# A change to a kernel

A Trainium2 kernel in raw Bass. Each change is traced through the code before it is run; then its result is given, and at the end why.

## The inputs

From the reference program:

~~~python
kernel_name = 'mk_xattn_ffn_d1_seqx_r4_b57ee9'
~~~

The reference program's inputs, by name, type and shape:

~~~text
x: float32 [32, 256, 256]
ctx_1024: float32 [32, 256, 256]
fside_Bx1xSxS2_0: float32 [32, 1, 256, 256]
L0_xattn_Wq: float32 [1024, 256]
L0_xattn_Wk: float32 [1024, 256]
L0_xattn_Wv: float32 [1024, 256]
L0_xattn_Wo: float32 [256, 1024]
L0_ffn_input_ids: int32 [2, 128]
L0_ffn_gate_w: float32 [16, 256]
L0_ffn_gate_b: float32 [16]
L0_ffn_w13: float32 [16, 256, 256]
L0_ffn_w2: float32 [16, 256, 128]
L0_ffn_w13_s: float32 [256, 256]
L0_ffn_w2_s: float32 [256, 128]
~~~

## The kernel

This version passes the check below. Parts that the changes do not touch are left out, as marked.

~~~python
from contextlib import ExitStack
import concourse.bass as bass
from concourse import mybir
F32 = mybir.dt.float32
F32R = mybir.dt.float32r
U32 = mybir.dt.uint32
I32 = mybir.dt.int32
BF16 = mybir.dt.bfloat16
ALU = mybir.AluOpType
ACT = mybir.ActivationFunctionType
AXX = mybir.AxisListType.X
P = 128
EPS = 1e-5
TOPK = 4
ROUTE_SCALE = 2.5
BIG = 3.0e38
DMA = 16
# ... lines 18 to 20 left out
BATCH_TOKENS = 256
BATCH_TILES = BATCH_TOKENS // P
GROUP_BATCHES = (26, 6)
GROUPS = len(GROUP_BATCHES)
GROUP_START = [sum(GROUP_BATCHES[:g]) for g in range(GROUPS + 1)]
EARLY = GROUP_START[-1] - 1
SET_BATCHES = 2
SET_TILES = SET_BATCHES * BATCH_TILES
SETS = GROUP_START[-1] // SET_BATCHES
GROUP_SETS = [n // SET_BATCHES for n in GROUP_BATCHES]
FIRST_SET = [start // SET_BATCHES for start in GROUP_START]
EARLY_SETS = SETS - 2
CLEAR_ROWS = 2 * P
def group_of(s):
    return sum(s >= start for start in FIRST_SET[1:GROUPS])
def units_filled(s):
    rows = (s - FIRST_SET[group_of(s)] + 1) * SET_BATCHES * BATCH_TOKENS * TOPK
    return ((rows + N_EXPERTS * (P - 1)) // P + 1) // 2
PAIRS_OF = [units_filled(FIRST_SET[g + 1] - 1) for g in range(GROUPS)]
TABLE_COLUMNS = [-(-2 * pairs // P) for pairs in PAIRS_OF]
# ... lines 41 to 47 left out
        self.sem, self.count = sem, 0
# ... lines 49 to 54 left out
class Ring:
# ... lines 56 to 58 left out
        self.size = size
    def tile(self, n):
        return self.tiles[n % self.size]
    def sem(self, n):
        return self.sems[n % self.size]
    def wait(self, eng, n):
        eng.wait_ge(self.sem(n), DMA * (n // self.size + 1))
def f32(ap):
    return ap.bitcast(F32)
def split_products(eng, out, left, right, first=True, last=True):
    eng.matmul(out, left[0], right[0], start=first, stop=False)
    eng.matmul(out, left[0], right[1], start=False, stop=False)
    return eng.matmul(out, left[1], right[0], start=False, stop=last)
class Shared:
    def __init__(self, ctx, nc, B, S, D, n_exp):
        def sb(name, shape, dt=F32):
            return ctx.enter_context(nc.sbuf_tensor(name, shape, dt))
        def sem(name):
            return ctx.enter_context(nc.semaphore(name))
        self.ident = sb("ident", [P, P])
# ... lines 79 to 84 stand in the diff
        self.ended = sb("ended", [P, sum(TABLE_COLUMNS)], I32)
        self.tri, self.ones = sb("tri", [P, P], BF16), sb("ones", [P, P], BF16)
        self.tile_at = sb("tile_at", [P, max(TABLE_COLUMNS)])
        self.warm = sb("warm", [P, 1])
        self.s_tri, self.s_warm = sem("s_tri"), sem("s_warm")
        self.s_scat = [[sem(f"s_scat{g}_{i}") for i in range(2)] for g in range(GROUPS)]
        self.s_xnout = [sem(f"s_xnout{i}") for i in range(2)]
# ... lines 92 to 94 left out
        at = -(-nc.sbuf_base // 32) * 32
# ... lines 96 to 110 left out
        self.sw2 = [w[:, 0, 512:512 + D] for w in self.wv]
        self.s_sw, self.s_swhi, self.s_swlo = (sem(n) for n in ("s_sw", "s_swhi", "s_swlo"))
        self.s_first_rows = [sem(f"s_first_rows{n}") for n in range(3)]
        self.s_rows_out = [sem(f"s_rows_out{i}") for i in range(4)]
# ... lines 115 to 120 stand in the diff
        again = [n for n in range(len(self.raw)) if n >= len(self.wv) and n not in (6, 7)]
        return e if e < len(self.raw) else again[e - len(self.raw)]
# ... lines 123 to 125 left out
    def load_weights(self, sp, e, w13T, w2T):
        first, second = self.raw_weights(e)
        sp.dma_start(first, w13T[e].rearrange("(k p) n -> p k n", p=P)).then_inc(self.s_weights[e], DMA)
# ... lines 129 to 134 stand in the diff
        eng.wait_ge(self.s_zero[s % 2], DMA * sum(self.clears_of(n) for n in range(s % 2, s + 1, 2)))
    def scattered_here(self, eng, b):
        g = sum(b >= start for start in GROUP_START[1:GROUPS])
        turns = (b - GROUP_START[g]) // 2 + 1
        eng.wait_ge(self.s_scat[g][b % 2], BATCH_TILES * TOPK * DMA * turns)
class Router:
    LEAD = N_EXPERTS // 2
    def __init__(self, ctx, nc, shared):
        def sb(what, shape, dt=F32):
            return ctx.enter_context(nc.sbuf_tensor("r_" + what, shape, dt))
        def sem(what):
            return ctx.enter_context(nc.semaphore("r_" + what))
        self.shared = shared
# ... lines 148 to 162 left out
        self.gap, self.kept = sb("gap", [P, N_EXPERTS]), sb("kept", [P, N_EXPERTS])
# ... lines 164 to 169 left out
        self.s_weight, self.s_ended, self.s_slot = sem("weight"), sem("ended"), sem("slot")
# ... lines 171 to 194 left out
        elif k in (3, 4):
# ... lines 196 to 198 left out
        elif k in (5, 6):
# ... lines 200 to 246 left out
    def place(self, eng, chain, s, k):
        opens = s in FIRST_SET
        rank, count = self.pos[s % 2][:, 0:SET_TILES, :], self.pos[s % 2][:, SET_TILES, :]
        ends, room, following = self.ends[:, s, :], self.room[:, :], self.following[:, :]
        fresh, gap, kept, within = self.fresh[:, :], self.gap[:, :], self.kept[:, :], self.within[:, :, :]
# ... lines 252 to 302 left out
        elif k in (14, 15, 16):
# ... lines 304 to 323 left out
    def tabulate(self, dve, g, k):
# ... lines 325 to 327 left out
        count, turn, back = (a[:, :] for a in self.passed)
        q, part = divmod(k, 5)
        at = sum(TABLE_COLUMNS[:g]) + q
# ... lines 331 to 348 left out
    shared.attention_operands = operands
def emit_attention(nc, shared, block, ident_dram, gate_wT, gate_b, iota, x, ctxT, mask, wqT, wkT, wvT, woT, x2, w13_sT, w2_sT, w13T, w2T):
    B, S, D = x.shape
    INNER = wqT.shape[1]
    DH = 64
    H = INNER // DH
    NT = S // P
    NK = D // P
    NP = H // 2
    NE = INNER // P
    G = B * H
# ... lines 360 to 364 left out
    V_STEPS = (12 - H, 13 - H, 4, 5)
    WO_STEPS = (15, H + 1, H + 7, H + 9)
    BN2_STEPS, AG2_STEP, XN2_STEPS, XN_OUT_STEP, RT_STEP, LG_STEP, LT_STEP = (7, 11), 12, (13, 15), 4, 3, 6, 8
    END_STEPS = 2
    router = shared.router
# ... lines 370 to 396 left out
    shared.scattered_before = scattered
    assert len(scatter_at) == scattered * BATCH_TILES * TOPK and len(reload_at) == scattered and max(scatter_at) < G
    TABLE_AT = RANKS_AT[FIRST_SET[1] - 1] + PLACED + 3
    SHARED_STEP = G - H + V_STEPS[-1] + 3
# ... lines 401 to 403 left out
    with ExitStack() as ctx:
        def sb(name, shape, dt=F32):
            return ctx.enter_context(nc.sbuf_tensor(name, shape, dt))
        def sem(name):
            return ctx.enter_context(nc.semaphore(name))
        def pair_of(name, shape):
            return sb(name + "_hi", shape, F32R), sb(name + "_lo", shape, F32R)
# ... lines 411 to 432 left out
        def x_tile(name, shape, dt):
            return {"x_in0": shared.rows.tile(3), "x_in1": shared.rows.tile(4)}.get(name) or sb(name, shape, dt)
        x_in = Ring(x_tile, sem, "x_in", 4, [P, NT, D], F32)
        c_in = Ring(sb, sem, "c_in", 2, [P, NK, S], F32)
        m_in = Ring(sb, sem, "m_in", 2, [P, NT, S], F32)
        s_x2out = shared.s_rows_out
        assert len(s_x2out) == x_in.size
        xn = shared.rows.tile(2)
# ... lines 441 to 467 left out
        xn2 = shared.rows.tiles[:2]
        xrT = pair_of("xrT", [P, NK, S])
# ... lines 470 to 477 left out
        s_bn2, s_agg2, s_veps2, s_rstd2, s_xn2 = (sem(n) for n in ("s_bn2", "s_agg2", "s_veps2", "s_rstd2", "s_xn2"))
# ... lines 479 to 488 left out
        s_pj, s_hi, s_pjfree = sem("s_pj"), sem("s_hi"), sem("s_pjfree")
        s_S, s_T, s_PV = sem("s_S"), sem("s_T"), sem("s_PV")
        s_max, s_exp, s_rinv, s_norm = sem("s_max"), sem("s_exp"), sem("s_rinv"), sem("s_norm")
        s_pthi, s_ptlo, s_atthi, s_attlo = sem("s_pthi"), sem("s_ptlo"), sem("s_atthi"), sem("s_attlo")
        s_bn, s_agg, s_veps, s_rstd, s_xn = sem("s_bn"), sem("s_agg"), sem("s_veps"), sem("s_rstd"), sem("s_xn")
        s_chi, s_clo = sem("s_chi"), sem("s_clo")
        uses, number = {}, {}
# ... lines 496 to 541 left out
        assert len(V_STEPS) == 2 * NT == len(WO_STEPS)
        def qk_buf(pair):
            return pair % QK_RING
        def half(a):
            return slice(a * DH, (a + 1) * DH)
        def stacked_here(eng, pair, a):
            eng.wait_ge(s_qkst[pair % 2][a], 2 * DMA * (pair // 2 + 1))
        shared.banks_read = [(s_pjfree, max(n for n in number.values() if n % 2 == i) + 1) for i in range(2)]
        shared.finished = [(s_pj, len(number)), (shared.s_warm, 1), (router.s_weight, SETS - 1), (s_attlo, G // 2)]
        @block.sync
        def _(sp):
            def load_x(n):
                if n < B:
                    if n >= x_in.size:
                        sp.wait_ge(s_x2out[n % x_in.size], DMA * (n // x_in.size))
                        sp.wait_ge(s_xn2, NT * (min(n - x_in.size, EARLY - 1) + 1))
                    sp.dma_start(x_in.tile(n)[:, :, :], x[n].rearrange("(p t) d -> p t d", p=P)).then_inc(x_in.sem(n), DMA)
            def load_context(n):
                if n < B:
                    if n >= c_in.size:
                        sp.wait_ge(s_clo, n - c_in.size + 1)
                    elif n:
                        sp.wait_ge(s_wlo, ways.index(c_in.tile(n)) + 1)
# ... lines 565 to 580 left out
            def stack(pair):
                src, to = qk_sp[qk_buf(pair)], qk_st[pair % 2]
# ... lines 583 to 585 left out
                for a in range(2):
                    if pair >= 2:
                        sp.wait_ge(s_S, 2 * (pair - 2) + a + 1)
                    sp.dma_start(f32(to[half(a), a, :, :]), f32(src[half(a), K_HI:Q_LO, :])).then_inc(s_qkst[pair % 2][a], DMA)
                    sp.dma_start(f32(to[half(1 - a), a, 0:2, :]), f32(src[half(a), K_HI:Q_LO + 1:Q_LO, :])).then_inc(
                        s_qkst[pair % 2][a], DMA)
            def store(b):
                sp.wait_ge(s_pjfree, number[("wo", b, WO_LAST)] + 1)
                sp.dma_start(x2[b].rearrange("(p t) d -> p t d", p=P), x_in.tile(b)[:, :, :]).then_inc(
                    s_x2out[b % x_in.size], DMA)
            def clear_sorted(s, n):
# ... lines 597 to 600 left out
                to = shared.sorted_rows[group_of(s)].rearrange("(c p r) d -> c p r d", p=DH, r=CLEAR_ROWS // DH)
                zeros = f32(qk_st[0][half(1), 0, K_LO, :])
                sp.dma_start(to[n], zeros.unsqueeze(1).broadcast_to([DH, CLEAR_ROWS // DH, D])).then_inc(shared.s_zero[s % 2], DMA)
            def store_normed(b):
# ... lines 605 to 610 stand in the diff
                    shared.scattered_here(sp, b - sv.size)
                sp.dma_start(sv.tile(b)[:, :, :], shared.xn_rows[b].rearrange("(p t) d -> p t d", p=P)).then_inc(sv.sem(b), DMA)
# ... lines 613 to 622 left out
            sp.wait_ge(s_wlo, ways.index(x_in.tile(1)) + 1)
# ... lines 624 to 629 left out
            for g in steps:
# ... lines 631 to 640 left out
                if g == WO_FROM + W_O - W_V:
                    sp.wait_ge(s_olo, W_O - W_V)
# ... lines 643 to 648 stand in the diff
                    sp.wait_ge(s_clo, B)
                    for m, source in ((0, w13_sT.rearrange("(k p) n -> p k n", p=P)), (1, w2_sT)):
# ... lines 651 to 663 stand in the diff
                        shared.load_weights(sp, n, w13T, w2T)
                if 0 <= g - WEIGHTS_STEP < 4:
                    sp.wait_ge(s_pj, number[("q", B * NP - 1)] + 1)
# ... lines 667 to 675 left out
        def _(pool):
# ... lines 677 to 769 left out
        def _(pe):
# ... lines 771 to 840 left out
            def scores(g):
                pair, a = divmod(g, 2)
# ... lines 843 to 846 left out
                for t in range(NT):
                    at = slice(t * P, (t + 1) * P)
# ... lines 849 to 860 left out
            def values(g):
                pair, a = divmod(g, 2)
# ... lines 863 to 891 left out
        def _(act):
# ... lines 893 to 895 left out
            def hi_part(what):
# ... lines 897 to 899 left out
                act.wait_ge(s_pj, number[what] + 1)
                ps = pj[number[what] % 2]
                if kind == "xT":
                    if n >= 2:
                        act.wait_ge(s_pj, number[("q", (n - 1) * NP - 1)] + 1)
                    last = act.activation(xnT[n % 2][0][:, :, :], ps[:, :].rearrange("p (k s) -> p k s", k=NK), ACT.Copy)
# ... lines 906 to 911 stand in the diff
                    if n and t == 0:
# ... lines 913 to 922 left out
            for g in steps:
# ... lines 924 to 938 left out
                if 0 <= n < G:
                    pair, a = divmod(n, 2)
# ... lines 941 to 955 left out
                if 0 <= n < G and n % 2:
                    pair = n // 2
# ... lines 958 to 978 left out
        def _(dve):
# ... lines 980 to 1006 left out
            def lo_part(what):
                kind, n = what[0], what[1]
                ps = pj[number[what] % 2]
                if kind == "lg":
                    dve.wait_ge(s_pj, number[what] + 1)
                    turn, at = divmod(n, SET_BATCHES)
# ... lines 1013 to 1019 left out
                if kind == "lt":
                    dve.wait_ge(s_pj, number[what] + 1)
                    tiles = min(SET_BATCHES, EARLY - n * SET_BATCHES) * NT
                    dve.reduce_sum(router.sc[n % 2][:, 0:tiles, :],
                                   ps[:, 0:tiles * 2 * N_EXPERTS].rearrange("p (t i e) -> p t e i", t=tiles, i=2), AXX).then_inc(s_pjfree, 1)
                    return
                if kind == "rk":
                    dve.wait_ge(s_pj, number[what] + 1)
                    router.keep_ranks(dve, n, ps).then_inc(s_pjfree, 1)
                    return
                if kind == "wo":
                    dve.wait_ge(s_pj, number[what] + 1)
                    half_at, t = divmod(what[2], NT)
                    if half_at:
                        dve.wait_ge(s_pjfree, number[("wo", n, t)] + 1)
                    xt = x_in.tile(n)[:, t, :]
                    last = dve.tensor_tensor(xt, ps[:, 0:D], xt, ALU.add)
                    last.then_inc(s_pjfree, 1)
                    return
# ... lines 1039 to 1044 stand in the diff
                    hi, lo = xnT[n % 2]
                    last = dve.tensor_tensor(lo[:, :, :], ps[:, :].rearrange("p (k s) -> p k s", k=NK), f32(hi[:, :, :]), ALU.subtract)
                elif kind == "v":
                    half_at, t = divmod(what[2], NT)
                    j = half_at * NP // 2
                    hi, lo = (V[:, t, j:j + NP // 2, at, :] for at in (slice(0, 4, 3), slice(1, 3)))
# ... lines 1051 to 1055 left out
                last.then_inc(s_pjfree, 1)
# ... lines 1057 to 1072 left out
            for g in steps:
# ... lines 1074 to 1091 left out
                if 0 <= n < G:
                    pair, a = divmod(n, 2)
# ... lines 1094 to 1145 left out
def emit_experts(nc, shared, block, x2, w13T, w2T, out):
    B, S, D = x2.shape
    N_EXP = w13T.shape[0]
    INTER = w2T.shape[1]
    NT, NK = S // P, D // P
    H1 = 2 * INTER
    LAST = B - 1
    router = shared.router
    assert B == GROUP_START[-1] and N_EXP == N_EXPERTS and S == BATCH_TOKENS and EARLY == LAST
    PARKED, LATE_AT = [0, 1, 2, LAST], 8
    units = [("dense", b) for b in PARKED if b != LAST]
    first_c = [sum(PAIRS_OF[:g]) for g in range(GROUPS + 1)]
# ... lines 1158 to 1170 left out
    at_dense = {u[1]: i for i, u in enumerate(units) if u[0] == "dense"}
    at_sorted = {first_c[u[1]] + u[2]: i for i, u in enumerate(units) if u[0] == "sorted"}
    in_turn = [u[1] for u in units if u[0] == "dense"]
    turn_of = {b: m for m, b in enumerate(in_turn)}
    before_last = [b for b in in_turn if b != LAST]
    SPLIT_STEPS = 12
    CHOOSE_AT = SPLIT_STEPS - 1
    LATE_RANKS = {SETS - 2: 0, SETS - 1: CHOOSE_AT + 9}
    LATE_PLACES, POOL_PLACES = 3, 2
    LATE_STEPS = -(-router.PLACE_STEPS // LATE_PLACES)
    POOL_STEPS = -(-router.PLACE_STEPS // POOL_PLACES)
    TABLE_AT = LATE_RANKS[SETS - 1] + LATE_STEPS + 1
    scattered = shared.scattered_before
    BATCH_STEPS, SCATTER_FROM = 4, 10
    scatter_at, fetch_at, at = {}, {}, SCATTER_FROM
    for b in range(scattered, B):
        if b // SET_BATCHES in LATE_RANKS:
            at = max(at, LATE_RANKS[b // SET_BATCHES] + (LATE_STEPS if b // SET_BATCHES == SETS - 1 else POOL_STEPS) + 2)
# ... lines 1189 to 1210 left out
        i, first, last = at_dense[b], gather_of[b * NT], gather_of[b * NT + 1]
# ... lines 1212 to 1220 left out
    for n, (load, store, kind, b) in enumerate(uses):
# ... lines 1222 to 1224 left out
    NACC, LATER, IN_BLOCKS = 12, 3, 4
# ... lines 1226 to 1235 left out
    def is_a(kind, i):
        return 0 <= i < U and units[i][0] == kind
    def is_last(i):
        return is_a("dense", i) and units[i][1] == LAST
    def works(i):
# ... lines 1241 to 1246 stand in the diff
        return ap.rearrange("(p t) d -> p t d", p=P)
    def quad_tiles(c):
        return slice(c % 2 * NT, (c % 2 + 1) * NT)
    with ExitStack() as ctx:
        def sb(name, shape, dt=F32):
            return ctx.enter_context(nc.sbuf_tensor(name, shape, dt))
        def sem(name):
            return ctx.enter_context(nc.semaphore(name))
        def pair_of(name, shape):
            return sb(name + "_hi", shape, F32R), sb(name + "_lo", shape, F32R)
        sorted_rows = shared.sorted_rows
        expert_rows = [nc.dram_tensor(f"expert_rows{g}", [2 * PAIRS_OF[g] * P, D], F32, kind="Internal").ap()
                       for g in range(GROUPS)]
        w13 = pair_of("w13", [P, N_EXP, NK, H1])
# ... lines 1261 to 1270 stand in the diff
        acc_of, acc_turn = [], []
        free_at = {n: LATER_FROM if n >= NACC - LATER else SPLIT_STEPS + 1 if n < IN_BLOCKS else n - NACC - 100 for n in range(NACC)}
        for load, store, kind, b in uses:
            n = min((n for n in range(NACC) if free_at[n] <= load), key=lambda n: free_at[n])
            acc_turn.append(acc_of.count(n))
            acc_of.append(n)
            free_at[n] = store
# ... lines 1278 to 1288 stand in the diff
        gate_act = [sb(f"gate_act{n}", [P, NT, INTER]) for n in range(2)] + [shared.gate_third]
        NXT, NGA = len(xT), len(gate_act)
# ... lines 1291 to 1294 left out
        raw_in = {n: max(e for e in range(N_EXP) if shared.raw_slot(e) == len(shared.wv) + n) for n in range(len(blocks))}
        ys = [blocks[YS_BLOCK + n].rearrange("p (t d) -> p t d", d=D) for n in range(NYS)]
        s_yst = [sem(f"e_yst{n}") for n in range(NYS)]
# ... lines 1298 to 1305 stand in the diff
        stored = DMA * B // len(shared.s_rows_out)
        loaded_before = [0, 0, 3 * DMA, 2 * DMA] + [0] * (OWN - 2) + [DMA] + [DMA * len(range(scattered + n, LAST, 2)) for n in range(2)]
        stored_before = [0, 0, stored, DMA] + [0] * (OWN - 2) + [stored] * LATER
        assert len(acc) == NACC and LATER_FROM > LATE_AT
# ... lines 1310 to 1314 left out
        pG = [ctx.enter_context(nc.psum_tensor(f"epG{n}", [P, NT, H1], F32)) for n in range(2)]
        pH = ctx.enter_context(nc.psum_tensor("epH", [P, 512], F32))
        pY = [ctx.enter_context(nc.psum_tensor(f"epY{n}", [P, NT, D], F32)) for n in range(2)]
        pR = ctx.enter_context(nc.psum_tensor("epR", [P, 512], F32))
# ... lines 1319 to 1322 left out
        s_T, s_xhi, s_xlo = sem("e_T"), sem("e_xhi"), sem("e_xlo")
        s_GU, s_act, s_lg, s_hid = sem("e_GU"), sem("e_act"), sem("e_lg"), sem("e_hid")
# ... lines 1325 to 1365 left out
        def attention_done(eng):
            for what, count in shared.finished:
                eng.wait_ge(what, count)
# ... lines 1369 to 1372 left out
        def _(sp):
# ... lines 1374 to 1377 left out
            def load_last():
                sp.wait_ge(shared.s_rows_out[LAST % 4], DMA * (LAST // 4 + 1))
                sp.dma_start(x_last[:, :, :], rows_of(x2[LAST])).then_inc(s_xlast, DMA)
            def xn_stored(b):
# ... lines 1382 to 1393 stand in the diff
                    sp.wait_ge(s_w13lo, N_EXP)
                    sp.wait_ge(s_w2lo, N_EXP)
# ... lines 1396 to 1404 stand in the diff
                if summed is not None:
# ... lines 1406 to 1408 left out
                sp.dma_start(acc[acc_of[use]][:, :, :], rows_of(x2[b])).then_inc(s_accin[acc_of[use]], DMA)
            def store_acc(use):
# ... lines 1411 to 1415 left out
                sp.dma_start(rows_of(out[b] if kind == SUM else x2[b]), acc[acc_of[use]][:, :, :]).then_inc(s_accout[acc_of[use]], DMA)
            def load_sorted(i):
                g, k = units[i][1:]
                c = sorted_number(i)
                if k == 0:
                    for b in (GROUP_START[g + 1] - 2, GROUP_START[g + 1] - 1):
# ... lines 1422 to 1428 stand in the diff
                c = sorted_number(i)
                q = c // 2
                sp.wait_ge(s_ysp, c + 1)
                sp.dma_start(rows_of(expert_rows[g][(k - 1) * S:(k + 1) * S, :]), ys[q % NYS][:, :, :]).then_inc(s_yst[q % NYS], DMA)
            def load_to_scatter(b):
                n = b - scattered
                if n >= 2:
# ... lines 1436 to 1441 stand in the diff
                sp.wait_ge(router.s_ended, g + 1)
                for q in range(TABLE_COLUMNS[g]):
                    n, at = min(P, 2 * PAIRS_OF[g] - q * P), 2 * first_c[g] + q * P
                    column = sum(TABLE_COLUMNS[:g]) + q
# ... lines 1446 to 1454 stand in the diff
                    load_weights(e, held)
                if i == TABLE_AT + 1:
                    spread_experts(1)
                if is_a("sorted", i + 6) and sorted_number(i + 6) % 2 == 0:
# ... lines 1459 to 1467 left out
            for n in range(NACC):
                sp.wait_ge(s_accout[n], stored_before[n] + DMA * acc_of.count(n))
        @block.gpsimd
        def _(pool):
# ... lines 1472 to 1485 left out
            def scatter(b, t, j):
# ... lines 1487 to 1496 left out
                rows = xn_last if b == LAST else to_scatter[n % 2]
# ... lines 1498 to 1516 left out
            for i in STEPS:
# ... lines 1518 to 1521 left out
                at = i - LATE_RANKS[SETS - 2] - 1
# ... lines 1523 to 1534 left out
        def _(pe):
            def transposed(i):
                u = units[i]
# ... lines 1538 to 1553 stand in the diff
                    pe.wait_ge(*shared.banks_read[w])
                for t in range(NT):
                    for k in range(NK):
                        last = pe.transpose(pT[w % 2][:, k, t * P:(t + 1) * P], rows[:, t, k * P:(k + 1) * P], shared.ident[:, :])
                last.then_inc(s_T, 1)
# ... lines 1559 to 1565 stand in the diff
                    if i == 0:
                        pe.wait_ge(shared.s_swlo, 1)
# ... lines 1568 to 1580 stand in the diff
                    if k2 == 0:
                        pe.wait_ge(s_et[g], DMA * TABLE_COLUMNS[g])
                    if g == 0 and NT * k2 < N_EXP:
                        pe.wait_ge(s_w13lo, NT * (k2 + 1))
                    if k2 % 2 == 0:
                        _, values = nc.values_load_multi_w_load_instructions(
                            expert_of[0:1, 2 * (first_c[g] + k2):2 * (first_c[g] + k2) + 4], engines=[pe.engine], min_val=0, max_val=N_EXP - 1,
                            skip_runtime_bounds_check_because="held below the number of experts")
                        for n2 in range(4):
                            experts[g, 2 * k2 + n2] = values[n2]
# ... lines 1591 to 1597 stand in the diff
                w = worked(i)
                pe.wait_ge(s_hid, w + 1)
                earlier = [n for n in range(i) if is_sorted(n) and hidden_at(n) is hidden_at(i)]
                if earlier:
                    pe.wait_ge(s_hlo, worked(earlier[-1]) + 1)
# ... lines 1603 to 1607 left out
            def down(i):
# ... lines 1609 to 1618 left out
                for t in range(NT):
                    if u[0] == "dense":
                        right = list(sw2)
                    else:
                        right = [w2e[:, bass.ds(experts[u[1], 2 * u[2] + t], 1), :] for w2e in w2]
                    last = split_products(pe, pY[w % 2][:, t, :], [a[:, t, :] for a in hT[w % NHT]], right, True, True)
# ... lines 1625 to 1631 stand in the diff
                if is_sorted(i - 2):
                    hidden_T(i - 2)
                if works(i - 4):
                    down(i - 4)
                for s, at in LATE_RANKS.items():
                    if i == at:
                        router.ranks(pe, s, pR).then_inc(s_rank, 1)
        @block.scalar
        def _(act):
            ATTENTION_INPUT_FROM = 6
            def weight_hi(e):
                shared.weights_here(act, e)
                if e == ATTENTION_INPUT_FROM:
                    for n in range(4):
                        act.wait_ge(shared.s_rows_out[n], DMA * (B // 4))
# ... lines 1647 to 1656 stand in the diff
            def gate_silu(i):
                w = worked(i)
                act.wait_ge(s_GU, w + 1)
                activated_free(act, i)
                act.activation(gate_act[w % NGA][:, :, :], gate_part(i), ACT.Silu).then_inc(s_act, 1)
            def keep_logits(i):
                w = worked(i)
                act.wait_ge(s_GU, w + 1)
                act.activation(router.sc[SET % 2][:, NT:2 * NT, :], pR[:, 0:NT * N_EXP].rearrange("p (t e) -> p t e", t=NT), ACT.Copy).then_inc(s_lg, 1)
# ... lines 1666 to 1671 left out
            def evict(i):
# ... lines 1673 to 1678 left out
                    act.wait_ge(s_w13lo, raw_in[YS_BLOCK + q] + 1)
                    act.wait_ge(s_w2lo, raw_in[YS_BLOCK + q] + 1)
# ... lines 1681 to 1686 stand in the diff
                last.then_inc(s_norm, 1)
            attention_done(act)
# ... lines 1689 to 1695 stand in the diff
                if works(i):
                    if is_last(i):
                        keep_logits(i)
                    gate_silu(i)
                if works(i - 2):
# ... lines 1701 to 1707 left out
        def _(dve):
# ... lines 1709 to 1724 left out
                dve.tensor_scalar(veps[:, :], mv[:, :, 1], EPS, None, ALU.add).then_inc(s_norm, 1)
            def shift():
# ... lines 1727 to 1733 stand in the diff
                hi, lo = xT[w % NXT]
                dve.tensor_tensor(lo[:, :, :], pT[w % 2][:, :, :], f32(hi[:, :, :]), ALU.subtract).then_inc(s_xlo, 1)
            def hidden(i):
                w = worked(i)
# ... lines 1738 to 1745 left out
            def add_shared(i):
# ... lines 1747 to 1751 left out
                to = acc[acc_of[use]]
                dve.tensor_tensor(to[:, :, :], pY[w % 2][:, :, :], to[:, :, :], ALU.add).then_inc(s_yde, 1)
            def combine(n, part):
# ... lines 1755 to 1768 left out
                if t == 0:
                    acc_here(dve, use)
                    dve.wait_ge(router.s_weight, b // SET_BATCHES + 1)
# ... lines 1772 to 1779 left out
            for i in STEPS:
                if is_a("dense", i - 5):
                    b = units[i - 5][1]
                    if joins[b]:
                        for n in range(b * NT, (b + 1) * NT):
                            if gather_of[n] + COMBINE < i:
                                dve.wait_ge(s_cadd, n + 1)
# ... lines 1787 to 1793 stand in the diff
                for e in weights_at.get(i, ()):
                    weight_lo(e)
                if works(i):
                    hidden(i)
                if works(i - 2):
# ... lines 1799 to 1804 left out
                for turn, (s, at) in enumerate(LATE_RANKS.items()):
                    if i == at:
                        dve.wait_ge(s_rank, turn + 1)
                        router.keep_ranks(dve, s, pR).then_inc(s_placed, 1)
# ... lines 1809 to 1819 left out
def program(nc, ins, out):
    B, S, D = ins["x"].shape
    n_exp = ins["gate_wT"].shape[1]
    x2 = nc.dram_tensor("x_plus_attention", [B, S, D], F32, kind="Internal").ap()
    comb = nc.dram_tensor("combination_weights", [B, n_exp, S], F32, kind="Internal").ap()
    with ExitStack() as ctx:
        shared = Shared(ctx, nc, B, S, D, n_exp)
# ... lines 1827 to 1829 left out
def kernel(**inputs):
# ... lines 1831 to 1848 left out
    ins = {n: nc.dram_tensor(f"in_{n}", a.shape, mybir.dt.from_np(a.dtype), kind="ExternalInput").ap()
# ... lines 1850 to 1854 left out
~~~

## The check

Each version is built for the chip and then run in the instruction-level simulator with its race detector on. The run must end, and the outputs must be finite and agree with the reference within bounds. A version can fail by a data race, a semaphore race, a deadlock, NaN or inf, wrong values, a read of memory that it has not written, or a refusal by the build. The simulator fills memory that was never written with NaN and refuses most reads of bytes that still belong to an earlier tile. The race detector takes semaphore waits and drains, with what follows from them, as order. Queue order serves between TensorE's matmuls and transposes, except in the row-tile case below; on another engine it does not order a compute instruction's write after an earlier compute instruction's read, whatever the distance. It also counts as data races, when nothing orders them, two engines on one PSUM bank and 32-partition quadrant, reads included; two matmuls from different row tiles of one tiling mode into one bank and quadrant; and two Pool instructions in which different Q7 cores both read or both write the same 16 partitions, the cores being counted from each operand's start partition. A wait on an engine's compute instruction covers its earlier compute instructions. Most reads of SBUF or PSUM bytes last written under another tensor's name are refused, padding included.

## Change 1, to the kernel above

~~~diff
--- before.py
+++ after.py
@@ -79,6 +79,7 @@
         self.gate = sb("gate", [P, D // P, n_exp])
         self.gate_b = sb("gate_b", [P, n_exp])
         self.iota = sb("iota", [P, n_exp])
+        rows_at = -(-nc.sbuf_base // 32) * 32
         self.rows = Ring(sb, sem, "rows", 5, [P, S // P, D], F32)
         self.slot = sb("slot", [P, B * S // P, TOPK], U32)
         self.weight = sb("weight", [P, B * S // P, TOPK])
@@ -115,6 +116,9 @@
         self.s_zero = [sem(f"s_zero{n}") for n in range(2)]
         self.sorted_rows = [nc.dram_tensor(f"sorted_rows{g}", [2 * PAIRS_OF[g] * P, D], F32, kind="Internal").ap()
                             for g in range(GROUPS)]
+        self.turned_rows = [nc.dram_tensor(f"turned_rows{part}", [EARLY, P, D // P, S], F32, kind="Internal").ap() for part in ("_hi", "_lo")]
+        self.s_turnout = sem("s_turnout")
+        self.turned_in = [nc.alloc_sbuf_tensor_at(f"turned_in{n}", [P, D // P, S], F32R, offset=rows_at + n * 4 * S // P * D)[:, :, :] for n in range(5)]
         self.xn_rows = nc.dram_tensor("xn_rows", [EARLY, S, D], F32, kind="Internal").ap()
         self.router = Router(ctx, nc, self)
     def raw_slot(self, e):
@@ -129,6 +133,10 @@
         sp.dma_start(second, w2T[e]).then_inc(self.s_weights[e], DMA)
     def weights_here(self, eng, e):
         eng.wait_ge(self.s_weights[e], 3 * DMA)
+    def load_turned(self, sp, b, part, to, sem):
+        if part == 0:
+            sp.wait_ge(self.s_turnout, 2 * DMA * (b + 1))
+        sp.dma_start(to, self.turned_rows[part][b]).then_inc(sem, DMA)
     def clears_of(self, s):
         return units_filled(s) - (0 if s in FIRST_SET else units_filled(s - 1))
     def cleared_here(self, eng, s):
@@ -605,6 +613,10 @@
                 sp.wait_ge(s_xn2, NT * (b + 1))
                 sp.dma_start(shared.xn_rows[b].rearrange("(p t) d -> p t d", p=P), xn2[b % 2][:, :, :]).then_inc(
                     shared.s_xnout[b % 2], DMA)
+            def store_turned(b):
+                sp.wait_ge(s_pjfree, number[("rT", b)] + 1)
+                for part in range(2):
+                    sp.dma_start(shared.turned_rows[part][b], f32(xrT[part][:, :, :])).then_inc(shared.s_turnout, DMA)
             def load_normed(b):
                 sp.wait_ge(shared.s_xnout[b % 2], DMA * (b // 2 + 1))
                 if b >= sv.size:
@@ -643,6 +655,8 @@
                     load_x(2)
                 if h == XN_OUT_STEP and 0 <= b - 2 < EARLY:
                     store_normed(b - 2)
+                if h == XN_OUT_STEP + 2 and 0 <= b - 2 < EARLY:
+                    store_turned(b - 2)
                 if g in reload_at:
                     load_normed(reload_at[g])
                 if g == SHARED_STEP - 6:
@@ -651,13 +665,17 @@
                         to = c_in.tiles[m][:, 0, :] if m else c_in.tiles[m][:, :, :]
                         sp.dma_start(to, source).then_inc(shared.s_sw, DMA)
                     sp.wait_ge(s_pj, number[("xT", B - 1)] + 1)
-                    sp.dma_start(xn[:, :, :], shared.xn_rows[0].rearrange("(p t) d -> p t d", p=P)).then_inc(shared.s_first_rows[0], DMA)
-                    for n in range(2):
-                        kept = B - x_in.size + n
-                        sp.wait_ge(s_x2out[n], DMA * (kept // x_in.size + 1))
-                        sp.wait_ge(s_xn2, NT * (kept + 1))
-                        sp.dma_start(x_in.tile(n)[:, :, :], shared.xn_rows[n + 1].rearrange("(p t) d -> p t d", p=P)).then_inc(
-                            shared.s_first_rows[n + 1], DMA)
+                    shared.load_turned(sp, 0, 0, xn[:, :, :], shared.s_first_rows[0])
+                    sp.wait_ge(s_x2out[0], DMA * ((B - x_in.size) // x_in.size + 1))
+                    sp.wait_ge(s_xn2, NT * (B - x_in.size + 1))
+                    shared.load_turned(sp, 0, 1, x_in.tile(0)[:, :, :], shared.s_first_rows[0])
+                if g == SHARED_STEP:
+                    sp.wait_ge(s_x2out[1], DMA * ((B - x_in.size + 1) // x_in.size + 1))
+                    sp.wait_ge(s_xn2, NT * (B - x_in.size + 2))
+                    shared.load_turned(sp, 1, 0, x_in.tile(1)[:, :, :], shared.s_first_rows[1])
+                    sp.wait_ge(shared.s_xnout[1], DMA * ((EARLY - 2) // 2 + 1))
+                    sp.wait_ge(s_pj, number[("rT", EARLY - 2)] + 1)
+                    shared.load_turned(sp, 1, 1, xn2[1][:, :, :], shared.s_first_rows[1])
                 if g == WEIGHTS_STEP - 4:
                     sp.wait_ge(s_pj, number[("v", B - 1, 2 * NT - 1)] + 1)
                     for n in range(2):
@@ -906,6 +924,7 @@
                 elif kind == "rT":
                     if n:
                         act.wait_ge(s_pj, number[("lg", n - 1)] + 1)
+                        act.wait_ge(shared.s_turnout, 2 * DMA * n)
                     last = act.activation(xrT[0][:, :, :], ps[:, :].rearrange("p (k s) -> p k s", k=NK), ACT.Copy)
                 elif kind == "v":
                     half_at, t = divmod(what[2], NT)
@@ -1039,6 +1058,8 @@
                 his[0] += 1
                 dve.wait_ge(s_hi, his[0])
                 if kind == "rT":
+                    if n:
+                        dve.wait_ge(shared.s_turnout, 2 * DMA * n)
                     hi, lo = xrT
                     last = dve.tensor_tensor(lo[:, :, :], ps[:, :].rearrange("p (k s) -> p k s", k=NK), f32(hi[:, :, :]), ALU.subtract)
                 elif kind == "xT":
@@ -1241,6 +1262,10 @@
         return 0 <= i < U and units[i][0] != "none"
     def worked(i):
         return sum(u[0] != "none" for u in units[:max(i, 0)])
+    def turns(i):
+        return is_a("sorted", i) or is_last(i)
+    def turned_before(i):
+        return sum(turns(n) for n in range(i))
     def sorted_number(i):
         return first_c[units[i][1]] + units[i][2]
     def rows_of(ap):
@@ -1261,10 +1286,11 @@
         w2 = pair_of("w2", [P, N_EXP, D])
         assert H1 == 2 * EXPERT_WIDTH
         sw13, sw2 = shared.sw13, shared.sw2
-        x_ln = [shared.rows.tile(n) for n in (2, 3, 4, 0)]
-        NLN = len(x_ln)
-        READY = len(shared.s_first_rows)
-        s_xln = shared.s_first_rows + [sem(f"e_xln{n}") for n in range(READY, NLN)]
+        READY = 2
+        s_freed = [sem(f"e_freed{n}") for n in range(2)]
+        def next_place():
+            return -(-nc.sbuf_base // 32) * 32
+        last_place = next_place()
         xn_last = sb("xn_last", [P, NT, D])
         s_xlast = sem("e_xlast")
         s_toscat = [sem(f"e_toscat{n}") for n in range(2)]
@@ -1278,11 +1304,12 @@
         blocks = shared.blocks
         acc = [blocks[7 - n // 2 * 4][:, n % 2 * NT * D:(n % 2 + 1) * NT * D].rearrange("p (t d) -> p t d", d=D) for n in range(IN_BLOCKS)]
         KEPT_ROWS = NACC - LATER - 1
-        acc += [sb(f"acc{n}", [P, NT, D]) for n in range(IN_BLOCKS, KEPT_ROWS)] + [shared.rows.tile(1)]
+        acc += [sb(f"acc{n}", [P, NT, D]) for n in range(IN_BLOCKS, KEPT_ROWS)] + [shared.rows.tile(0)]
         OWN = NACC - LATER - 2
         s_accin, s_accout = [sem(f"e_accin{n}") for n in range(OWN)], [sem(f"e_accout{n}") for n in range(OWN)]
         s_accin[2:2], s_accout[2:2] = [shared.s_gate, shared.s_sw], [shared.s_rows_out[LATER], shared.s_ident]
         NXG = 3
+        xg_place = next_place()
         xg = [sb(f"xg{n}", [P, QUAD_TILES, D]) for n in range(NXG)]
         s_xg = [sem(f"e_xg{n}") for n in range(NXG)]
         xT = [pair_of(f"exT{n}", [P, NK, S]) for n in range(2)] + [shared.x_third]
@@ -1298,8 +1325,26 @@
         NCB = 3
         cbuf = [blocks[n].rearrange("p (j d) -> p j d", d=D) for n in range(NCB)]
         s_cg = [sem(f"e_cg{n}") for n in range(NCB)]
+        scatter_place = next_place()
         to_scatter = [sb(f"to_scatter{n}", [P, NT, D]) for n in range(2)]
         x_last = to_scatter[1]
+        FIRST_IN, QUADS, DENSE_AHEAD = 2, 3, 4
+        turned_in = [[shared.turned_in[n] for n in pair] for pair in ((2, 3), (4, 1))]
+        turned_in += [[nc.alloc_sbuf_tensor_at(f"turned_first{part}", [P, NK, S], F32R, offset=at)[:, :, :] for part, at in enumerate((scatter_place, last_place))]]
+        turned_in += [[nc.alloc_sbuf_tensor_at(f"turned_xg{n}_{part}", [P, NK, S], F32R, offset=xg_place + (2 * n + part) * 4 * NT * D)[:, :, :]
+                       for part in range(2)] for n in range(NXG)]
+        s_turned_in = shared.s_first_rows + s_xg
+        before_in = [0] * QUADS + [DMA * len(range(n, first_c[-1] // 2, NXG)) for n in range(NXG)]
+        last_quad = [max(q for q in range(first_c[-1] // 2) if q % NXG == n) for n in range(NXG)]
+        buffer_of, buffer_turn, last_user = [], [], {}
+        for m, b in enumerate(before_last):
+            i = at_dense[b]
+            allowed = [FIRST_IN] if m == FIRST_IN else [0, 1] + [QUADS + n for n in range(NXG) if i - DENSE_AHEAD >= at_sorted[2 * last_quad[n] + 1] - 1]
+            n = min(allowed, key=lambda n: (last_user.get(n, -2 if n < FIRST_IN else -1), n))
+            assert i - DENSE_AHEAD > last_user.get(n, -9) or m < QUADS
+            buffer_turn.append(buffer_of.count(n))
+            buffer_of.append(n)
+            last_user[n] = i
         acc += [xn_last] + to_scatter
         s_accin += [s_xlast] + s_toscat
         s_accout += shared.s_rows_out[0:LATER]
@@ -1382,12 +1427,14 @@
                 sp.wait_ge(shared.s_xnout[b % 2], DMA * (b // 2 + 1))
             def load_dense(b):
                 m = before_last.index(b)
-                if m >= NLN:
-                    sp.wait_ge(s_T, worked(at_dense[before_last[m - NLN]]) + 1)
-                if m == READY:
-                    xn_stored(EARLY - 1 - (EARLY - 1) % 2)
-                sp.wait_ge(shared.s_xnout[b % 2], DMA * (b // 2 + 1))
-                sp.dma_start(x_ln[m % NLN][:, :, :], rows_of(shared.xn_rows[b])).then_inc(s_xln[m % NLN], DMA)
+                n = buffer_of[m]
+                if buffer_turn[m]:
+                    user = max(q for q in range(m) if buffer_of[q] == n)
+                    sp.wait_ge(s_GU, worked(at_dense[before_last[user]]) + 1)
+                elif n >= QUADS:
+                    sp.wait_ge(s_T, turned_before(at_sorted[2 * last_quad[n - QUADS] + 1]) + 1)
+                for part in range(2):
+                    shared.load_turned(sp, b, part, f32(turned_in[n][part]), s_turned_in[n])
             def load_acc(use):
                 kind, b = uses[use][2:]
                 if acc_of[use] < IN_BLOCKS and acc_turn[use] == 0:
@@ -1396,9 +1443,9 @@
                 if acc_of[use] >= NACC - LATER and acc_turn[use] == 0:
                     for b2 in (LAST - 1, LAST):
                         shared.scattered_here(sp, b2)
-                    sp.wait_ge(s_T, worked(at_dense[LAST]) + 1)
+                    sp.wait_ge(s_T, turned_before(at_dense[LAST]) + 1)
                 if acc_of[use] == KEPT_ROWS and acc_turn[use] == 0:
-                    xn_stored(EARLY - 1 - EARLY % 2)
+                    xn_stored(EARLY - 1 - (EARLY - 1) % 2)
                 if acc_turn[use]:
                     sp.wait_ge(s_accout[acc_of[use]], stored_before[acc_of[use]] + DMA * acc_turn[use])
                 summed = use_of.get((PARK, b)) if kind == SUM else None
@@ -1422,7 +1469,7 @@
                         shared.scattered_here(sp, b)
                 q = c // 2
                 if q >= NXG:
-                    sp.wait_ge(s_T, worked(at_sorted[2 * (q - NXG) + 1]) + 1)
+                    sp.wait_ge(s_T, turned_before(at_sorted[2 * (q - NXG) + 1]) + 1)
                 sp.dma_start(xg[q % NXG][:, :, :], rows_of(sorted_rows[g][k * S:(k + 2) * S, :])).then_inc(s_xg[q % NXG], DMA)
             def store_sorted(i):
                 g, k = units[i][1:]
@@ -1436,6 +1483,8 @@
                     shared.scattered_here(sp, b - 2)
                 elif n == 1:
                     sp.wait_ge(s_norm, NORMED)
+                elif n == 0:
+                    sp.wait_ge(s_GU, worked(at_dense[before_last[FIRST_IN]]) + 1)
                 sp.wait_ge(shared.s_xnout[b % 2], DMA * (b // 2 + 1))
                 sp.dma_start(to_scatter[n % 2][:, :, :], rows_of(shared.xn_rows[b])).then_inc(s_toscat[n % 2], DMA)
             def spread_experts(g):
@@ -1446,9 +1495,10 @@
                     sp.dma_start(expert_of[0:1, at:at + n], shared.ended[0:n, column:column + 1]).then_inc(s_et[g], DMA)
             attention_done(sp)
             for i in STEPS:
-                if is_a("dense", i + 5) and not is_last(i + 5) and before_last.index(units[i + 5][1]) >= READY:
-                    load_dense(units[i + 5][1])
+                if is_a("dense", i + DENSE_AHEAD) and not is_last(i + DENSE_AHEAD) and i + DENSE_AHEAD > FIRST_IN:
+                    load_dense(units[i + DENSE_AHEAD][1])
                 if i == -2:
+                    load_dense(before_last[FIRST_IN])
                     load_last()
                     spread_experts(0)
                 for e, held in again_at.get(i, ()):
@@ -1538,16 +1588,12 @@
                 if is_last(i):
                     pe.wait_ge(s_norm, NORMED)
                     rows = xn_last
-                elif u[0] == "dense":
-                    m = before_last.index(u[1])
-                    pe.wait_ge(s_xln[m % NLN], DMA * (m // NLN + 1))
-                    rows = x_ln[m % NLN]
                 else:
                     c = sorted_number(i)
                     q = c // 2
                     pe.wait_ge(s_xg[q % NXG], DMA * (q // NXG + 1))
                     rows = xg[q % NXG][:, quad_tiles(c), :]
-                w = worked(i)
+                w = turned_before(i)
                 if w >= 2:
                     pe.wait_ge(s_xlo, w - 1)
                 else:
@@ -1559,7 +1605,14 @@
             experts = {}
             def gate_up(i):
                 u, w = units[i], worked(i)
-                pe.wait_ge(s_xlo, w + 1)
+                if turns(i):
+                    pe.wait_ge(s_xlo, turned_before(i) + 1)
+                    right = xT[turned_before(i) % NXT]
+                else:
+                    m = before_last.index(u[1])
+                    n = buffer_of[m]
+                    pe.wait_ge(s_turned_in[n], before_in[n] + 2 * DMA * (buffer_turn[m] + 1))
+                    right = turned_in[n]
                 if w >= 2:
                     pe.wait_ge(s_hid, w - 1)
                 if u[0] == "dense":
@@ -1568,13 +1621,13 @@
                     for half in range(2):
                         for k in range(NK):
                             last = split_products(pe, pG[w % 2][:, half, :], [w13s[:, k, half * INTER:(half + 1) * INTER] for w13s in sw13],
-                                                  [a[:, k, :] for a in xT[w % NXT]], k == 0, k == NK - 1)
+                                                  [a[:, k, :] for a in right], k == 0, k == NK - 1)
                     if is_last(i):
                         pe.wait_ge(s_placed, 1)
                         for t in range(NT):
                             for k in range(NK):
                                 last = split_products(
-                                    pe, pR[:, t * N_EXP:(t + 1) * N_EXP], [a[:, k, t * P:(t + 1) * P] for a in xT[w % NXT]],
+                                    pe, pR[:, t * N_EXP:(t + 1) * N_EXP], [a[:, k, t * P:(t + 1) * P] for a in right],
                                     [w13s[:, k, H1:H1 + N_EXP] for w13s in sw13], k == 0, k == NK - 1)
                 else:
                     g, k2 = u[1], u[2]
@@ -1591,7 +1644,7 @@
                     for t in range(NT):
                         e = experts[g, 2 * k2 + t]
                         for k in range(NK):
-                            last = split_products(pe, pG[w % 2][:, t, :], [a[:, k, t * P:(t + 1) * P] for a in xT[w % NXT]],
+                            last = split_products(pe, pG[w % 2][:, t, :], [a[:, k, t * P:(t + 1) * P] for a in right],
                                                   [w13e[:, bass.ds(e, 1), k, :] for w13e in w13], k == 0, k == NK - 1)
                 last.then_inc(s_GU, 1)
             def hidden_T(i):
@@ -1625,7 +1678,7 @@
                 last.then_inc(s_y, 1)
             attention_done(pe)
             for i in STEPS:
-                if works(i + 2):
+                if turns(i + 2):
                     transposed(i + 2)
                 if works(i):
                     gate_up(i)
@@ -1647,10 +1700,10 @@
                 a = shared.raw_weights(e)[0]
                 act.activation(split13(e, 0), a, ACT.Copy).then_inc(s_whi, 1)
             def x_hi(i):
-                w = worked(i)
+                w = turned_before(i)
                 act.wait_ge(s_T, w + 1)
                 if w >= NXT:
-                    act.wait_ge(s_GU, w - NXT + 1)
+                    act.wait_ge(s_GU, worked([n for n in range(i) if turns(n)][-NXT]) + 1)
                 elif w == NXT - 1:
                     act.wait_ge(s_w13lo, 1)
                 act.activation(xT[w % NXT][0][:, :, :], pT[w % 2][:, :, :], ACT.Copy).then_inc(s_xhi, 1)
@@ -1681,6 +1734,7 @@
                 act.activation(ys[q % NYS][:, quad_tiles(c), :], pY[w % 2][:, :, :], ACT.Copy).then_inc(s_ysp, 1)
             def apply_norm():
                 act.wait_ge(s_norm, SHIFT)
+                act.wait_ge(s_GU, worked(at_dense[before_last[FIRST_IN]]) + 1)
                 for t in range(NT):
                     last = act.activation(xn_last[:, t, :], x_last[:, t, :], ACT.Identity,
                                           bias=nmr[:, t:t + 1], scale=rstd[:, t:t + 1])
@@ -1689,7 +1743,7 @@
             for i in STEPS:
                 if is_a("sorted", i - 5):
                     evict(i - 5)
-                if works(i + 2):
+                if turns(i + 2):
                     x_hi(i + 2)
                 for e in weights_at.get(i, ()):
                     weight_hi(e)
@@ -1727,7 +1781,7 @@
                 dve.wait_ge(s_norm, INVERSE)
                 dve.scalar_tensor_tensor(nmr[:, :], mv[:, :, 0], -1.0, rstd[:, :], ALU.mult, ALU.mult).then_inc(s_norm, 1)
             def x_lo(i):
-                w = worked(i)
+                w = turned_before(i)
                 dve.wait_ge(s_xhi, w + 1)
                 if w == NXT - 1:
                     dve.wait_ge(s_w13lo, 2)
@@ -1787,7 +1841,7 @@
                     add_shared(i - 5)
                 if is_last(i + 4):
                     shift()
-                if works(i + 2):
+                if turns(i + 2):
                     x_lo(i + 2)
                 for n in gather_at.get(i - COMBINE, ()):
                     combine(n, 0)
~~~

### Trace

1. Hunks in order.
 - `Shared`: records `rows_at`. It adds DRAM `turned_rows_hi/_lo`, `s_turnout`, five F32R tensors `turned_in0..4` over the rows ring, and `load_turned`.
 - Attention, sync: `store_turned` writes `xrT` to DRAM. The first-row loads now fetch turned rows into `xn`, `x_in.tile(0)`, `x_in.tile(1)` and `xn2[1]`.
 - Attention, scalar and vector: a wait on `s_turnout` before `xrT` is rewritten.
 - Experts: `x_ln` is removed. `turned_in` buffer pairs are built on the rows ring, `to_scatter0`, `xn_last` and the `xg` buffers. `acc` takes `rows.tile(0)`.
 - Experts, counts: transposes, `x_hi` and `x_lo` run only for sorted units and the last dense one, with `turned_before`. `gate_up` takes `right` from `xT` or `turned_in`. Waits are added in `load_to_scatter` and `apply_norm`.

2. Shapes. S = 256, P = 128, NT = 2. `xn` is `[P, NT, D]` and the DRAM source is `[P, D // P, S]`. D is 256, since the `pj` bank of 512 fp32 is viewed as `k=NK` times S, so NK = 2. Both shapes are [128, 2, 256] and one tile takes 2048 bytes per partition. The stride `4 * S // P * D` is 4*256//128*256 = 2048, and `rows_at` is rounded to 32 like the other base. Thus `turned_in{n}` covers exactly `rows.tile(n)`. The shapes and addresses agree.

3. Does `store_turned` race with the next `xrT` write? It waits for `s_pjfree` at `number[("rT", b)] + 1`, the vector subtract that follows the scalar copy through `s_hi`. Two DMAs give 32 per batch. For n = 1 both writers wait for 32; for n = 30, for 960. The next store cannot start before those waits, so each full count stands for completed stores. It closes on both `act.wait_ge(shared.s_turnout, 2 * DMA * n)` and the vector twin.

4. Does that wait cycle? The store of batch b-2 is issued at h = 6, after its rT at `RT_STEP` 3, and the next rT lies one batch later. The waits point backwards in program order. No cycle appears in the printed lines.

5. First loads, write after read. `xn` waits for the last xT product as before. `x_in.tile(0)` has kept batch 28: `s_x2out[0]` at 16*8 and `s_xn2` at 2*29. `x_in.tile(1)` has batch 29: 16*8 and 2*30. `xn2[1]` last holds odd batch 29: `s_xnout[1]` at 16*(29//2+1) = 240, and the transposes of rT 29 by `s_pj`. These destinations are free when overwritten.

6. Who writes the first two dense buffers, and under which name? The loads are
 `shared.load_turned(sp, 0, 0, xn[:, :, :], ...)`, with `xn = shared.rows.tile(2)`;
 `shared.load_turned(sp, 0, 1, x_in.tile(0)[:, :, :], ...)`, where `x_tile` returns `shared.rows.tile(3)`;
 then `x_in.tile(1)`, which is `rows.tile(4)`, and `xn2[1]`, which is `rows.tile(1)`.
 Each destination is the rows tensor itself, written under its rows name.

7. Who reads them? `turned_in = [[shared.turned_in[n] for n in pair] for pair in ((2, 3), (4, 1))]`. Units 0 and 1 are dense batches 0 and 1 and take buffers 0 and 1: for m = 0 the smallest key is (-2, 0), for m = 1 it is (-2, 1). `gate_up(0)` waits for `s_turned_in[0]` at 0 + 32 and multiplies `right = turned_in[0]`. Those are tensors `turned_in2` and `turned_in3`, separate allocations by `alloc_sbuf_tensor_at`.

8. Is there a write under `turned_in2` before that read? `load_dense` writes `f32(turned_in[n][part])` under the right name, but it is called only for `i + DENSE_AHEAD > FIRST_IN` and once for `before_last[FIRST_IN]`. Units 0 and 1 are skipped, because the early loads of step 6 were meant to cover them. So the last writer of the bytes is a DMA into `rows` tile 2, and the reader names `turned_in2`. The check refuses most reads of bytes last written under another tensor's name. The wait orders the bytes and their values would be right, yet the ownership does not match. The first matmul of unit 0 meets it on every schedule.

9. Third dense buffer: `turned_first0` lies on `to_scatter0` and `turned_first1` on `xn_last`, loaded at i = -2 under their own names. Afterwards `load_to_scatter` n = 0 and `apply_norm` wait for the unit's `s_GU`. Name and order close here.

10. The `xg` pairs: `xg` is QUAD_TILES*D*4 bytes, and two parts of 2048 fit if QUAD_TILES is 4, which the `(k + 2) * S` slice implies. The first reuse waits for `s_T` of the last quad's second unit through `turned_before`, and later reuse for `s_GU` of the previous user. `before_in` counts 16 per quad load, then 32 per turned pair. It closes.

11. `acc` on `rows.tile(0)`: `xn_stored(30)` covers the last even batch, and `attention_done` covers the attention reads. The load and later reads use the rows name. Closed.

12. Transpose counts: `x_hi` waits for `s_GU` of the third earlier turning unit, matching NXT = 3, and `s_xlo` is compared with `turned_before`. Unit and semaphore counts agree.

13. Legality: DMA goes into SBUF from DRAM with fp32 on both sides, since turned destinations pass through `f32(...)` or are F32 already. The matmul sees F32R on both operands. The Trainium skill's PSUM page limits a matmul output to one bank, and outputs are unchanged. `s_freed` is created and unused. The total of semaphores cannot be formed from the printed lines.

14. Forecast: ordering, counts and shapes hold in the printed code. The certain fault is the name mismatch of step 8, met as soon as the first expert matmul reads `turned_in2`. The expected end is a refused read of bytes that belong to the rows tensor. The remaining doubt is whether left-out lines affect that ownership.

Verdict before the run: it reads memory that it has not written, or goes out of bounds (chance of passing: 8 in 100).

### Result

The version read memory that it had not written, or went out of bounds.

~~~text
RuntimeError: Attempt to read data for sbuf tensor turned_in2_64 (id: 43) accessed memory that's potentially conflicting with
  - rows2 (line 75, 
~~~

## Trying a fix

Step 8 found this fault. The refused tensor `turned_in2_64` (id 43) is part 0 of `turned_in[0]`; `rows2`, created through the helper at line 75, is `xn`, the first load's destination. The message is cut after that line number. Steps 6 and 7 list three sibling destinations.

~~~diff
--- before.py
+++ after.py
@@ -666,15 +666,15 @@
                         sp.dma_start(to, source).then_inc(shared.s_sw, DMA)
                     sp.wait_ge(s_pj, number[("xT", B - 1)] + 1)
-                    shared.load_turned(sp, 0, 0, xn[:, :, :], shared.s_first_rows[0])
+                    shared.load_turned(sp, 0, 0, f32(shared.turned_in[2]), shared.s_first_rows[0])
                     sp.wait_ge(s_x2out[0], DMA * ((B - x_in.size) // x_in.size + 1))
                     sp.wait_ge(s_xn2, NT * (B - x_in.size + 1))
-                    shared.load_turned(sp, 0, 1, x_in.tile(0)[:, :, :], shared.s_first_rows[0])
+                    shared.load_turned(sp, 0, 1, f32(shared.turned_in[3]), shared.s_first_rows[0])
                 if g == SHARED_STEP:
                     sp.wait_ge(s_x2out[1], DMA * ((B - x_in.size + 1) // x_in.size + 1))
                     sp.wait_ge(s_xn2, NT * (B - x_in.size + 2))
-                    shared.load_turned(sp, 1, 0, x_in.tile(1)[:, :, :], shared.s_first_rows[1])
+                    shared.load_turned(sp, 1, 0, f32(shared.turned_in[4]), shared.s_first_rows[1])
                     sp.wait_ge(shared.s_xnout[1], DMA * ((EARLY - 2) // 2 + 1))
                     sp.wait_ge(s_pj, number[("rT", EARLY - 2)] + 1)
-                    shared.load_turned(sp, 1, 1, xn2[1][:, :, :], shared.s_first_rows[1])
+                    shared.load_turned(sp, 1, 1, f32(shared.turned_in[1]), shared.s_first_rows[1])
                 if g == WEIGHTS_STEP - 4:
                     sp.wait_ge(s_pj, number[("v", B - 1, 2 * NT - 1)] + 1)
~~~

All four early DMAs now write the same bytes under the names that `gate_up` reads, with the fp32 view that `load_dense` already uses. Addresses, waits and semaphore counts stay the same, and no space is added. The waits already cover the old row uses. The remaining risk is a later fault that the early refusal hid, in the reuse of the `xg` buffers or in left-out lines, so a pass is likely but not certain. Chance of passing: 73 in 100.

The patched version failed with a data race.

~~~text
RaceCondition: Single-core race (core 0)
WRITE(gate_act0) without proper synchronization with prior op READ(xrT_hi) that updates s_turnout to 976, but this WRITE only waited on s_turnout >= 960. The prior op is SDMA packets on HWDGE queue of SP (qSPDynamicHW) engines 0,1,2,3,4,5,6,7,8,9,10,11,12,13,14,15 (#1458 on engine 0).
Prior Instruction I-2591 :  SP DMACopy wait:S[s_pjfree]>=888 out=[dt.float32@turned_rows_hi_set+1966080:[[512, 128], [1, 512]]] in=[dt.float32@xrT_hi_set:[[512, 128], [1, 512]]] queue=qSPDynamicHW mode=Copy oob_is_err=True cce_op=AluOpType.bypass single_packet=False ant_dge_precooked=True  update:S[s_turnout]+=16
Current Instruction I-56219 : ACT Activation wait:S[e_GU]>=1 out=[dt.float32@gate_act0_set:[[256, 128], [1, 256]]] in=[dt.float32@epG0_set:[[512, 128], [1, 256]], 0, 1, 0] func=ActivationFunctionType.Silu  update:S[e_act]++1
~~~

### A second try, on top of the first

The run shows that the first fault is gone and that another one, hidden by it, now shows. The write of `gate_act0` by `gate_silu` (I-56219, `e_GU` at 1) races with the read of `xrT_hi` by DMA I-2591. The DRAM offset 1966080 is 30 * 128 * 512, so this is part 0 of `store_turned(30)`, which raises `s_turnout` from 960 to 976; part 1 raises it to 992. The scalar engine waited only for 2 * 16 * 30 = 960, before rT 30. No later rT waits for the last store, and `shared.finished` omits it, though the change added that reader of the attention tensors. A repair must cover both parts before expert tensors reuse their bytes. The list behind `attention_done` serves every engine that calls it, while a wait in `gate_silu` would be the scalar engine's alone.

~~~diff
--- before.py
+++ after.py
@@ -556,5 +556,6 @@
             eng.wait_ge(s_qkst[pair % 2][a], 2 * DMA * (pair // 2 + 1))
         shared.banks_read = [(s_pjfree, max(n for n in number.values() if n % 2 == i) + 1) for i in range(2)]
-        shared.finished = [(s_pj, len(number)), (shared.s_warm, 1), (router.s_weight, SETS - 1), (s_attlo, G // 2)]
+        shared.finished = [(s_pj, len(number)), (shared.s_warm, 1), (router.s_weight, SETS - 1), (s_attlo, G // 2),
+                           (shared.s_turnout, 2 * DMA * EARLY)]
         @block.sync
         def _(sp):
~~~

With `EARLY` at 31 the new wait asks for 992, the exact total of both parts, so the scalar, sync and tensor engines enter the expert loop after both reads of `xrT`. The vector and Pool engines likely call `attention_done` too, or follow the scalar engine. The stores are issued before the expert part, so no cycle appears. A further race in the reused buffers, reached only later, remains the main risk. Chance of passing: 77 in 100.

The patched version passed the check.

The run confirms the two patches together; the first alone failed, the second was not run without it, and the patched version was not run on a chip. The first patch only settles names, since the addresses written stay the same. The second cures the race by adding the missing order. It gives up any overlap of the last `xrT` store with expert work on engines that call `attention_done`. That the vector and Pool engines call it rests on left-out lines.

## Why change 1 failed

Two rules decide the case. The first is the check's own: most reads of bytes last written under another tensor's name are refused. Before the change both sides used one name, since `x_ln` was made of `shared.rows` tiles. For this read only the checker objects: shapes and addresses agree, and `pe.wait_ge(s_turned_in[n], ...)` at 32 orders both DMAs before the matmul, so a chip would find the right bytes (not run).

The second is that a DMA still reading a buffer must be waited for before an engine writes those bytes again, under whatever name. A DMA's completion semaphore shows that it has finished, and the Trainium skill's page "DMA: Bandwidth & Descriptors" counts a DMA as landed only at its full increment. Before the change no DMA read `xrT` in the printed lines; its readers were the vector subtract that makes `lo`, whose result the matmuls need, and the matmuls, which the `s_pj` entry of `shared.finished` covers. This second hazard is real on a chip too: the store could send overwritten bytes to `turned_rows`.

The trace in hindsight. The forecast was right about the first refusal, which steps 6 to 8 decided. Step 14's "ordering, counts and shapes hold in the printed code" claims too much for the ordering, as the second run showed. Step 3 follows the waits only up to 960, for rT 30, and asks only about the next `xrT` write. Batch 30 has no next rT, and the write that follows is an expert tensor's over the same bytes. The patched version waits for the full 992 through `shared.finished`. Step 4's claim about cycles rests partly on left-out schedule lines; the passing run found no deadlock.

To carry over. When a change adds a second tensor over an existing buffer's bytes, check that every first load, prefetches in an earlier phase included, writes under the name the reader uses. Also check that the last store out of a freed buffer is waited for.
